# A change to a kernel

A Trainium2 kernel in raw Bass. Each change is traced through the code before it is run; then its result is given, and at the end why.

## The inputs

From the reference program:

~~~python
kernel_name = 'mk_gnn_ffn_d2_gnn_r8_08fe4e'
~~~

The reference program's inputs, by name, type and shape:

~~~text
x: float32 [6250, 256]
src: int32 [106250]
dst: int32 [106250]
edge_attr_64: float32 [106250, 64]
edge_weight: float32 [106250]
L0_gnn_W_edge: float32 [64, 256]
L0_gnn_W_rel: float32 [256, 256]
L0_gnn_b_rel: float32 [256]
L0_gnn_W_root: float32 [256, 256]
L0_gnn_gamma: float32 [256]
L0_gnn_beta: float32 [256]
L0_gnn_W_res: float32 [256, 256]
L0_ffn_Wg: float32 [256, 8]
L0_ffn_bg: float32 [8]
L0_ffn_W1: float32 [8, 256, 512]
L0_ffn_b1: float32 [8, 512]
L0_ffn_W2: float32 [8, 512, 256]
L0_ffn_b2: float32 [8, 256]
L1_gnn_W: float32 [256, 256]
L1_gnn_b: float32 [256]
L1_gnn_W1: float32 [256, 256]
L1_gnn_b1: float32 [256]
L1_gnn_W2: float32 [256, 256]
L1_gnn_b2: float32 [256]
L1_ffn_W1: float32 [256, 1024]
L1_ffn_b1: float32 [1024]
L1_ffn_Wg: float32 [1024, 8]
L1_ffn_bg: float32 [8]
L1_ffn_Wd: float32 [8, 1024, 256]
L1_ffn_bd: float32 [8, 256]
~~~

## The kernel

This version passes the check below. Parts that the changes do not touch are left out, as marked.

~~~python
from contextlib import ExitStack
import numpy as np
import concourse.bass as bass
from concourse import mybir
FP32 = mybir.dt.float32
BF16 = mybir.dt.bfloat16
I32 = mybir.dt.int32
ALU = mybir.AluOpType
ACT = mybir.ActivationFunctionType
AX = mybir.AxisListType
EngineType = mybir.EngineType
P = 128
D = 256
KD = D // P
NODES = 6250
TILES = -(-NODES // P)
NODES_PAD = TILES * P
SLOTS = TILES + 1
EDGES = 106250
COLS = 832
EDGES_PAD = COLS * P
ATTR = 64
UNROLL = 16
SLOT = 4
STEPS = -(-(EDGES // P + TILES) // UNROLL) * UNROLL
# ... lines 26 to 31 left out
GROUP = 7
GROUPS = TILES // GROUP
# ... lines 34 to 40 left out
REC0 = 2
# ... lines 42 to 57 left out
class Core:
    def __init__(self, nc, ctx):
        self.nc, self.ctx, self.live = nc, ctx, []
    def sb(self, ctx, name, shape, dt):
        return ctx.enter_context(self.nc.sbuf_tensor(name, shape, dt))
    def ps(self, ctx, name, shape, dt=FP32):
        return ctx.enter_context(self.nc.psum_tensor(name, shape, dt))
    def sem(self, name):
        s = self.nc.alloc_semaphore(name=name)
        self.live.append(s)
        return s
# ... lines 69 to 74 left out
def phase(f):
# ... lines 76 to 82 left out
class At:
    def __init__(self, step, u, i, n):
        self.step, self.u, self.i, self.n = step, u, i, n
# ... lines 86 to 103 left out
def rows_pass(c, name, x_in, ys=None, place=None, top=0, prob=None, x_out=None, norm=None, beside=None):
    nc = c.nc
    with ExitStack() as ctx:
        x = c.sb(ctx, name + "_x", [P, 2, GROUP, D], FP32)
        passed = c.sem(name + "_passed")
        loaded = [c.sem(f"{name}_loaded{u}") for u in range(2)]
        if ys is not None:
            r = c.sb(ctx, name + "_r", [P, 2, top, GROUP, D], FP32)
            z = c.sb(ctx, name + "_z", [P, 2, GROUP, D], FP32)
            at = c.sb(ctx, name + "_at", [P, 2, GROUP, top], I32)
# ... lines 114 to 117 left out
            added = c.sem(name + "_added")
# ... lines 119 to 136 left out
        block = ctx.enter_context(nc.Block())
# ... lines 138 to 140 left out
        def _(sp):
            def body(g, u):
                if old(g, 2):
                    sp.wait_ge(normed if ys is None else added, g - 1)
                sp.dma_start(x[:, u], tiles_view(x_in)[bass.ds(g, 1)].rearrange("o p a d -> p (o a) d")).then_inc(loaded[u], 16)
            pairs(sp, GROUPS, body)
        if ys is not None:
            @block.gpsimd
            def _(pool):
                def body(g, u):
# ... lines 151 to 155 left out
                    for t in range(GROUP):
                        for k in range(top):
                            pool.indirect_dma_start(
                                out=r[:, u, k, t], out_offset=None, in_=ys,
                                in_offset=bass.IndirectOffsetOnAxis(ap=at[:, u, t, k:k + 1], axis=0)).then_inc(got[u], 16)
                pairs(pool, GROUPS, body)
        @block.vector
        def _(dve):
            def body(g, u):
                if ys is not None:
# ... lines 166 to 180 left out
                    rows = z
                else:
                    dve.wait_ge(loaded[u], (g // 2) * 16 + 16)
                    rows = x
# ... lines 185 to 240 left out
            def _(pe):
                def body(g, u):
                    pe.wait_ge(normed, g + 1)
                    for a in range(GROUP):
                        if old(g, 1):
                            pe.wait_ge(copied, g * GROUP + (a + 1 - GROUP))
                        for k in range(KD):
                            last = nc.tensor.transpose(pt[a][:, k], y[:, u, a, k * P:(k + 1) * P], ident[:])
                        last.then_inc(turned, 1)
                pairs(pe, GROUPS, body)
@phase
def finish_graph(c, name, x_in, z_t, w, ident, mv, x_out, xn_t=None, scale=None, shift=None, b_row=None, beside=None):
    nc = c.nc
    first = xn_t is not None
    with ExitStack() as ctx:
# ... lines 256 to 262 left out
        loaded = [c.sem(f"{name}_loaded{u}") for u in range(SLOT)]
# ... lines 264 to 268 left out
        added = c.sem(name + "_added")
        stats = c.sem(name + "_stats")
        passed = c.sem(name + "_passed")
        block = ctx.enter_context(nc.Block())
# ... lines 273 to 275 left out
        def _(sp):
            def body(at):
                if now := at(0):
                    t, v, i = now
                    if old(t, SLOT):
                        sp.wait_ge(added, t - (SLOT - 1))
                    sp.dma_start(x[:, v], tile_rows(x_in, t)).then_inc(loaded[v], 16)
            pipeline(sp, TILES, 1, body)
# ... lines 284 to 335 left out
        def _(dve):
            def body(at):
# ... lines 338 to 350 left out
                if now := at(3):
# ... lines 352 to 359 left out
                    nc.vector.tensor_tensor(y[:, v], a, po[v % 2][:].rearrange("p k n -> p (k n)"), ALU.add).then_inc(added, 1)
                if now := at(4):
                    t, v, i = now
                    dve.wait_ge(added, t + 1)
                    dve.sem_inc(passed, 1)
                    nc.vector.bn_stats(st[:, bass.ds(t, 1)].rearrange("p o s -> p (o s)"), y[:, v]).then_inc(stats, 1)
# ... lines 366 to 370 left out
def gate_pass(c, name, x_in, mv, eps, xn, scores, ident, wg, bg_row, w1=None, b1=None, beside=None):
# ... lines 372 to 374 left out
    with ExitStack() as ctx:
# ... lines 376 to 387 left out
        loaded = [c.sem(f"{name}_loaded{u}") for u in range(SLOT)]
# ... lines 389 to 396 left out
        passed = c.sem(name + "_passed")
        block = ctx.enter_context(nc.Block())
# ... lines 399 to 401 left out
        def _(sp):
            def body(at):
                if now := at(0):
                    t, v, i = now
                    if old(t, SLOT):
                        sp.wait_ge(normed, t - (SLOT - 1))
                    sp.dma_start(x[:, v], tile_rows(x_in, t)).then_inc(loaded[v], 16)
                if now := at(2):
                    t, v, i = now
                    sp.wait_ge(normed, t + 1)
                    sp.dma_start(tile_rows(xn, t), y[:, v]).then_inc(stored[v], 16)
            pipeline(sp, TILES, 3, body)
            for v in range(SLOT):
                sp.wait_ge(stored[v], 16 * ((TILES + SLOT - 1 - v) // SLOT))
        @block.vector
        def _(dve):
# ... lines 418 to 420 left out
            def body(at):
                if now := at(1):
                    t, v, i = now
                    dve.wait_ge(loaded[v], i * 16 + 16)
# ... lines 425 to 427 left out
                    nc.vector.tensor_scalar(y[:, v], x[:, v], mv[:, bass.ds(t, 1), 0], rs[:, bass.ds(t, 1)],
                                            ALU.subtract, ALU.mult).then_inc(normed, 1)
                if now := at(2):
                    t, v, i = now
                    dve.wait_ge(turned, t + 1)
                    if old(t, SLOT):
                        dve.wait_ge(hidden, t * 2 - (SLOT * 2 - 2)) if hidden_layer else dve.wait_ge(gated, t - (SLOT - 1))
                        dve.sem_inc(passed, 1)
                    nc.vector.tensor_copy(x_t[:, v], pt[v % 2][:]).then_inc(copied, 1)
                if now := at(4):
                    t, v, i = now
                    dve.wait_ge(gated, t + 1)
                    nc.vector.tensor_tensor(scores[:, bass.ds(t, 1)].rearrange("p o e -> p (o e)"), pg[v % 2][:, 0:EXPERTS],
                                            bg_row[:], ALU.add).then_inc(kept, 1)
# ... lines 442 to 493 left out
class Prefetch:
    def __init__(self, c, name, items):
        self.items, self.sem = items, c.nc.alloc_semaphore(name=name + "_fetched")
    def start(self, block):
        @block.sync
        def _(sp):
            for tile, src in self.items:
                sp.dma_start(tile, src).then_inc(self.sem, 16)
    def finish(self, block):
        @block.scalar
        def _(act):
            act.wait_ge(self.sem, 16 * len(self.items))
@phase
def tile_ids(c, src_flat, dst_flat, ids_src, ids_dst, rec0, posrec, src_cols, dst_cols, ew_cols, beside):
    nc = c.nc
    with ExitStack() as ctx:
        s_i = c.sb(ctx, "ids_s", [P, COLS], I32)
        d_i = c.sb(ctx, "ids_d", [P, COLS], I32)
        t_i = c.sb(ctx, "ids_t", [P, 2, COLS], I32)
        t_b = c.sb(ctx, "ids_b", [P, 2, COLS], BF16)
        r0 = c.sb(ctx, "ids_r0", [P, COLS, REC0], I32)
        sc = c.sb(ctx, "ids_sc", [P, COLS], I32)
        dc = c.sb(ctx, "ids_dc", [P, COLS], I32)
        ec = c.sb(ctx, "ids_ec", [P, COLS], FP32)
        loaded = c.sem("ids_loaded")
# ... lines 519 to 522 left out
        block = ctx.enter_context(nc.Block())
        @block.sync
        def _(sp):
            sp.dma_start(s_i[:], src_flat.rearrange("(p j) -> p j", p=P)).then_inc(loaded, 16)
            sp.dma_start(d_i[:], dst_flat.rearrange("(p j) -> p j", p=P)).then_inc(loaded, 16)
# ... lines 528 to 532 left out
            sp.dma_start(ids_dst.rearrange("(p j) -> p j", p=P), t_b[:, 1]).then_inc(stored, 16)
            sp.wait_ge(made, 2)
            sp.dma_start(rec0.rearrange("(p j) w -> p (j w)", p=P), r0[:].rearrange("p j w -> p (j w)")).then_inc(stored, 16)
# ... lines 536 to 538 left out
        def _(dve):
            dve.wait_ge(loaded, 32)
            nc.vector.tensor_scalar(t_i[:, 0], s_i[:], 7, None, ALU.arith_shift_right)
            nc.vector.tensor_scalar(t_i[:, 1], d_i[:], 7, None, ALU.arith_shift_right).then_inc(shifted, 1)
            dve.wait_ge(shifted, 1)
            nc.vector.tensor_copy(t_b[:], t_i[:]).then_inc(made, 1)
            nc.vector.tensor_scalar(r0[:, :, 0], s_i[:], NODES_PAD - 1, None, ALU.min)
            nc.vector.tensor_copy(r0[:, :, 1].bitcast(FP32), d_i[:]).then_inc(made, 1)
            dve.wait_ge(loaded_cols, 48)
            nc.vector.tensor_copy(posrec[:, :, 1].bitcast(FP32), sc[:])
            nc.vector.tensor_scalar(posrec[:, :, 2], dc[:], NODES_PAD - 1, None, ALU.min)
# ... lines 550 to 556 stand in the diff
        hit = c.sb(ctx, name + "_hit", [P, 2, RANK_LEN], BF16)
        part = c.sb(ctx, name + "_part", [P, RANK_BLOCKS], FP32)
        cnt = c.sb(ctx, name + "_cnt", [P, 1], FP32)
        small = c.sb(ctx, name + "_small", [P, 8], FP32)
        small_i = c.sb(ctx, name + "_small_i", [P, 2], I32)
        ge = c.sb(ctx, name + "_ge", [P, STEPS], FP32)
        rows = c.sb(ctx, name + "_rows", [1, 2, STEPS], FP32)
        pm = c.ps(ctx, name + "_pm", [P, 512])
        pt = [c.ps(ctx, f"{name}_pt{i}", [1, 512]) for i in range(4)]
        loaded = [c.sem(f"{name}_loaded{u}") for u in range(2)]
        counted = c.sem(name + "_counted")
        small_done = c.sem(name + "_small_done")
        product = c.sem(name + "_product")
        table = c.sem(name + "_table")
        passed = c.sem(name + "_passed")
        bucket, fold, before, lower, diff, ones, steps = (consts[k] for k in (
# ... lines 573 to 578 stand in the diff
                if not (static(k) and k < 2):
                    sp.wait_ge(counted, k - 1)
                for h in range(HALVES):
                    sp.dma_start(ids_b[h * 64:h * 64 + 64, u],
                                 ids_h[h:h + 1, bass.ds(k * RANK_LEN, RANK_LEN)].broadcast_to([64, RANK_LEN])).then_inc(loaded[u], 16)
            pairs(sp, RANK_BLOCKS, body)
        @block.vector
        def _(dve):
            def body(k, u):
                dve.wait_ge(loaded[u], (k // 2) * 32 + 32)
                if not (static(k) and k < 2):
                    dve.wait_ge(counted, k - 1)
                nc.vector.tensor_scalar(hit[:, u], ids_b[:, u], bucket[:, 0:1], 0.0, ALU.is_equal, ALU.add,
                                        accum_out=part[:, bass.ds(k, 1)]).then_inc(counted, 1)
            pairs(dve, RANK_BLOCKS, body)
            dve.wait_ge(counted, RANK_BLOCKS)
            nc.vector.reduce_sum(cnt[:], part[:], AX.X).then_inc(small_done, 1)
            dve.wait_ge(product, 1)
            nc.vector.tensor_copy(small[:, 0:2], pm[:, 0:2]).then_inc(small_done, 1)
            nc.vector.tensor_scalar(base[:], pm[:, 0:1], -1.0, None, ALU.add)
            dve.wait_ge(small_done, 2)
            nc.vector.tensor_scalar(small_i[:, 0:1], small[:, 1:2], float(P - 1), None, ALU.add).then_inc(small_done, 1)
            dve.wait_ge(small_done, 3)
            nc.vector.tensor_scalar(small_i[:, 1:2], small_i[:, 0:1], 7, None, ALU.arith_shift_right).then_inc(small_done, 1)
# ... lines 603 to 607 left out
            nc.vector.scalar_tensor_tensor(small[:, 4:5], small[:, 3:4], -float(P), small[:, 0:1],
                                           ALU.mult, ALU.add).then_inc(small_done, 1)
# ... lines 610 to 613 left out
            for i in range(2):
                s = slice(i * (STEPS // 2), (i + 1) * (STEPS // 2))
                nc.vector.scalar_tensor_tensor(rows[:, 0, s], steps[0:1, s], float(P), pt[i][:, 0:STEPS // 2],
                                               ALU.mult, ALU.add)
                last = nc.vector.tensor_scalar(rows[:, 1, s], pt[2 + i][:, 0:STEPS // 2], -1.0, None, ALU.add)
            last.then_inc(small_done, 1)
            dve.wait_ge(small_done, 9)
            nc.vector.tensor_scalar(tab[:, 0], rows[:, 0], float(EDGES_PAD - P), None, ALU.min)
            nc.vector.tensor_scalar(tab[:, 1], rows[:, 1], float(P), None, ALU.mult).then_inc(table, 1)
        @block.tensor
        def _(pe):
# ... lines 625 to 629 left out
            pe.wait_ge(small_done, 7)
            nc.tensor.matmul(pm[:, 3:4], diff[:], small[:, 4:5], start=True, stop=True).then_inc(product, 1)
            pe.wait_ge(small_done, 8)
            for i in range(2):
                s = slice(i * (STEPS // 2), (i + 1) * (STEPS // 2))
                nc.tensor.matmul(pt[i][:, 0:STEPS // 2], small[0:SLOTS, 5:6], ge[0:SLOTS, s], start=True, stop=True)
# ... lines 636 to 641 stand in the diff
    B = 3
    cuts = [(s, min(512, RANK_LEN - s)) for s in range(0, RANK_LEN, 512)]
    rows8 = COLS // 8
    with ExitStack() as ctx:
        ids_b = c.sb(ctx, name + "_ids", [P, B, RANK_LEN], BF16)
        hit = c.sb(ctx, name + "_hit", [P, RANK_LEN], BF16)
        run = c.sb(ctx, name + "_run", [P, 2, RANK_LEN], FP32)
# ... lines 649 to 652 left out
        pp = [c.ps(ctx, f"{name}_pp{u}", [HALVES, 512]) for u in range(4)]
        pt = [c.ps(ctx, f"{name}_pt{u}", [P, 4, P]) for u in range(2)]
        loaded = [c.sem(f"{name}_loaded{u}") for u in range(B)]
# ... lines 656 to 659 left out
        summed = c.sem(name + "_summed")
# ... lines 661 to 664 left out
        bucket, halves = consts["bucket"], consts["halves"]
        ids_h = ids.rearrange("(h n) -> h n", h=HALVES)
        flat_h = pos_flat.rearrange("(h n) -> h n", h=HALVES)
        nk = len(cuts)
        block = ctx.enter_context(nc.Block())
        @block.sync
        def _(sp):
            for k in range(RANK_BLOCKS):
                if k >= B:
                    sp.wait_ge(hits, k - (B - 1))
                for h in range(HALVES):
                    sp.dma_start(ids_b[h * 64:h * 64 + 64, k % B],
                                 ids_h[h:h + 1, k * RANK_LEN:(k + 1) * RANK_LEN].broadcast_to([64, RANK_LEN])).then_inc(loaded[k % B], 16)
            for u in range(2):
                sp.wait_ge(stored[u], 16 * (RANK_BLOCKS // 2))
            sp.dma_start(by_col[:], pos_flat.rearrange("(b r p) -> r b p", b=8, p=P)).then_inc(reloaded, 16)
        @block.vector
        def _(dve):
            nc.vector.memset(unit[:], 1.0).then_inc(unit_set, 1)
            dve.wait_ge(unit_set, 1)
            for k in range(RANK_BLOCKS):
                u = k % 2
                dve.wait_ge(loaded[k % B], 16 * HALVES * (k // B + 1))
                if k >= 1:
                    dve.wait_ge(placed, k)
                nc.vector.tensor_scalar(hit[:], ids_b[:, k % B], bucket[:, 0:1], None, ALU.is_equal).then_inc(hits, 1)
# ... lines 691 to 694 left out
                nc.vector.tensor_tensor_scan(run[:, u], unit[:], hit[:], start, ALU.mult, ALU.add).then_inc(scanned, 1)
                dve.wait_ge(scanned, k + 1)
                if k >= 2:
                    dve.wait_ge(summed, (k - 1) * nk)
                nc.vector.tensor_tensor(place[:, u], run[:, u], hit[:], ALU.mult).then_inc(placed, 1)
# ... lines 700 to 704 left out
        def _(pe):
            for k in range(RANK_BLOCKS):
                pe.wait_ge(placed, k + 1)
                for n, (s, m) in enumerate(cuts):
                    if k * nk + n >= 4:
                        pe.wait_ge(kept, k * nk + n - 3)
                    nc.tensor.matmul(pp[(k * nk + n) % 4][:, 0:m], halves[:], place[:, k % 2, s:s + m],
                                     start=True, stop=True).then_inc(summed, 1)
# ... lines 713 to 718 left out
        def _(act):
            for k in range(RANK_BLOCKS):
                u = k % 2
                if k >= 2:
                    act.wait_ge(stored[u], 16 * (k // 2))
                for n, (s, m) in enumerate(cuts):
                    act.wait_ge(summed, k * nk + n + 1)
                    nc.scalar.activation(flat[:, u, s:s + m], pp[(k * nk + n) % 4][:, 0:m], ACT.Copy).then_inc(kept, 1)
                act.wait_ge(kept, (k + 1) * nk)
                act.dma_start(flat_h[:, k * RANK_LEN:(k + 1) * RANK_LEN], flat[:, u]).then_inc(stored[u], 16)
        beside(block)
@phase
def aggregate_edges(c, name, table, rec, rec_words, tab, node_ids, agg_t, attr_t=None, w_edge=None, beside=None):
    nc = c.nc
    U = UNROLL
    with ExitStack() as ctx:
        with_attr = attr_t is not None
        rb = c.sb(ctx, name + "_rec", [P, U, rec_words], I32)
        rows = c.sb(ctx, name + "_rows", [P, U, D], FP32)
        pick = c.sb(ctx, name + "_pick", [P, U, P], FP32)
        msg = rows
        if with_attr:
            at = c.sb(ctx, name + "_attr", [ATTR, U, P], FP32)
            pe_edge = [c.ps(ctx, f"{name}_pe{u}", [P, 512]) for u in range(2)]
            got_at = [c.sem(f"{name}_got_at{u}") for u in range(U)]
            edge_done = [c.sem(f"{name}_edge_done{u}") for u in range(U)]
            msg_done = [c.sem(f"{name}_msg_done{u}") for u in range(U)]
        else:
            picked = [c.sem(f"{name}_picked{u}") for u in range(U)]
        pa = [c.ps(ctx, f"{name}_pa{u}", [P, KD, P]) for u in range(2)]
        got_rec = [c.sem(f"{name}_got_rec{u}") for u in range(U)]
        got_rows = [c.sem(f"{name}_got_rows{u}") for u in range(U)]
        summed = [c.sem(f"{name}_summed{u}") for u in range(U)]
        added = [c.sem(f"{name}_added{u}") for u in range(U)]
        zeroed = c.sem(name + "_zeroed")
        passed = c.sem(name + "_passed")
        block = ctx.enter_context(nc.Block())
        if beside is not None:
            beside(block)
        def wait_steps_before(eng, sem, u, i, back):
            if u >= back:
                eng.wait_ge(sem[u - back], i + 1)
            elif not static(i):
                eng.wait_ge(sem[u - back + U], i * 1)
        def numbers(engine, row, s0, top):
            return nc.values_load_multi_w_load_instructions(
                tab[0:1, row, bass.ds(s0, 4)], engines=(engine,), min_val=0, max_val=top,
                skip_runtime_bounds_check_because="the table is clamped to this range when it is made")[1]
        @block.sync
        def _(sp):
            def body(s0, i):
                for u in range(U):
                    if u % 4 == 0:
                        start = numbers(EngineType.SP, 0, s0 + u, EDGES_PAD - P)
                    wait_steps_before(sp, summed, u, i, U)
                    sp.dma_start(rb[:, u], rec[bass.ds(start[u % 4], P), :]).then_inc(got_rec[u], 16)
            unrolled(sp, STEPS, body)
        if with_attr:
            @block.scalar
            def _(act):
                def body(s0, i):
                    for u in range(U):
                        if u % 4 == 0:
                            start = numbers(EngineType.Activation, 0, s0 + u, EDGES_PAD - P)
                        wait_steps_before(act, summed, u, i, U)
                        act.dma_start(at[:, u], attr_t[:, bass.ds(start[u % 4], P)]).then_inc(got_at[u], 16)
                unrolled(act, STEPS, body)
        @block.gpsimd
        def _(pool):
            row_word = 0 if with_attr else 1
            def body(s0, i):
                for u in range(U):
                    wait_steps_before(pool, summed, u, i, U)
                    if not static(i):
                        pool.sem_inc(passed, 1)
                    pool.wait_ge(got_rec[u], i * 16 + 16)
                    pool.sem_inc(passed, 1)
                    pool.indirect_dma_start(
                        out=rows[:, u], out_offset=None, in_=table,
                        in_offset=bass.IndirectOffsetOnAxis(ap=rb[:, u, row_word:row_word + 1], axis=0),
                    ).then_inc(got_rows[u], 16)
            unrolled(pool, STEPS, body)
        @block.vector
        def _(dve):
            nc.vector.memset(agg_t[:] if with_attr else agg_t[:, :, NODES_PAD:], 0.0).then_inc(zeroed, 1)
            dve.wait_ge(zeroed, 1)
            def front(u, i, shift):
                dve.wait_ge(got_rec[u], i * 16 + 16)
                wait_steps_before(dve, summed, u, i, U)
                if with_attr:
                    nc.vector.tensor_scalar(pick[:, u], node_ids[:, bass.ds(shift, P)], rb[:, u, 1:2].bitcast(FP32),
                                            None, ALU.is_equal)
                    dve.wait_ge(got_rows[u], i * 16 + 16)
                    dve.wait_ge(edge_done[u], i + 1)
                    nc.vector.tensor_tensor(msg[:, u], rows[:, u], pe_edge[u % 2][:, 0:D], ALU.mult).then_inc(msg_done[u], 1)
                else:
                    nc.vector.tensor_scalar(pick[:, u], node_ids[:, bass.ds(shift, P)], rb[:, u, 0:1].bitcast(FP32),
                                            rb[:, u, 2:3].bitcast(FP32), ALU.is_equal, ALU.mult).then_inc(picked[u], 1)
            def back(u, i, shift):
                dve.wait_ge(summed[u], i + 1)
                wait_steps_before(dve, added, u, i, 1)
                at_tile = agg_t[:, :, bass.ds(shift, P)]
                nc.vector.tensor_tensor(at_tile, at_tile, pa[u % 2][:], ALU.add).then_inc(added[u], 1)
            def body(s0, i):
                shifts = []
                for u in range(U):
                    if u % 4 == 0:
                        shifts += numbers(EngineType.DVE, 1, s0 + u, TILES * P)
                    front(u, i, shifts[u])
                    if u:
                        back(u - 1, i, shifts[u - 1])
                back(U - 1, i, shifts[-1])
            unrolled(dve, STEPS, body)
        @block.tensor
        def _(pe):
            def edge(u, i):
                pe.wait_ge(got_at[u], i * 16 + 16)
                wait_steps_before(pe, msg_done, u, i, 2)
                nc.tensor.matmul(pe_edge[u % 2][:, 0:D], at[:, u], w_edge[:], start=True, stop=True).then_inc(edge_done[u], 1)
# ... lines 838 to 848 left out
            def body(s0, i):
                for u in range(U):
                    if with_attr:
                        edge(u, i)
                        if u:
                            add_up(u - 1, i)
                    else:
                        add_up(u, i)
                if with_attr:
                    add_up(U - 1, i)
            unrolled(pe, STEPS, body)
@phase
def first_dense(c, agg_t, xn_t, w_rel, w_root, b_rel, gamma, beta, eps, scale, shift, beside=None):
    nc = c.nc
    with ExitStack() as ctx:
# ... lines 864 to 871 left out
        passed = c.sem("fd_passed")
# ... lines 873 to 875 left out
        block = ctx.enter_context(nc.Block())
# ... lines 877 to 879 left out
        def _(pe):
            def body(g, u):
                if not (static(g) and g < 2):
                    pe.wait_ge(relued, g * 2 - 2)
                for m in range(KD):
                    steps = [(w, x, k) for w, x in ((w_rel, agg_t), (w_root, xn_t)) for k in range(KD)]
                    for n, (w, x, k) in enumerate(steps):
                        last = nc.tensor.matmul(ph[u][m][:, 0:WIDE], w[:, k, m * P:(m + 1) * P],
                                                x[:, k, bass.ds(g * WIDE, WIDE)], start=n == 0, stop=n == len(steps) - 1)
                last.then_inc(multiplied, 1)
            pairs(pe, WIDES, body)
        @block.scalar
        def _(act):
            def body(g, u):
                act.wait_ge(multiplied, g + 1)
                act.sem_inc(passed, 1)
                for m in range(KD):
                    nc.scalar.activation(agg_t[:, m, bass.ds(g * WIDE, WIDE)], ph[u][m][:, 0:WIDE], ACT.Relu,
                                         bias=b_rel[:, m:m + 1]).then_inc(relued, 1)
            pairs(act, WIDES, body)
            act.wait_ge(small, 1)
            nc.scalar.activation(sd[:], mv[:, :, 1], ACT.Sqrt, bias=eps[:, 0:1]).then_inc(root, 1)
# ... lines 902 to 921 left out
class RecordScatter:
    def __init__(self, c, ctx, posrec, rec1):
        self.c, self.posrec, self.rec1 = c, posrec, rec1
        self.stage = c.sb(ctx, "sr_stage", [P, 2, UNROLL, 1 + REC1], I32)
        self.at = 0
    def part(self, block, name, groups):
# ... lines 928 to 934 left out
        passed = c.sem(name + "_sr_passed")
# ... lines 936 to 982 left out
        block = ctx.enter_context(nc.Block())
# ... lines 984 to 988 left out
            nc.vector.tensor_copy(lo_ids[:], consts["node_ids"][:, 0:P])
            nc.vector.tensor_copy(hi_ids[:], consts["node_ids"][:, 0:TILES])
# ... lines 991 to 996 left out
            def body(g, u):
                if not (static(g) and g < 2):
                    dve.wait_ge(multiplied, g - 1)
                j = bass.ds(g * UNROLL, UNROLL)
                nc.vector.tensor_tensor(lo[:, u], lo_ids[:].unsqueeze(1).broadcast_to([P, UNROLL, P]),
                                        hl[:, 1, j].unsqueeze(2).broadcast_to([P, UNROLL, P]), ALU.is_equal)
                nc.vector.tensor_tensor(hi[:, u], hi_ids[:].unsqueeze(1).broadcast_to([P, UNROLL, TILES]),
                                        hl[:, 0, j].unsqueeze(2).broadcast_to([P, UNROLL, TILES]), ALU.is_equal).then_inc(made, 1)
                dve.wait_ge(made, g + 1)
                nc.vector.tensor_tensor(hw[:, u], hi[:, u], ew[:, j].unsqueeze(2).broadcast_to([P, UNROLL, TILES]),
                                        ALU.mult).then_inc(weighted, 1)
# ... lines 1008 to 1020 left out
        def _(act):
            act.wait_ge(small, 2)
            nc.scalar.activation(sd[:], deg[:, 1], ACT.Sqrt).then_inc(root, 1)
            act.wait_ge(small, 4)
            act.dma_start(dinv_row.rearrange("(t p) -> t p", p=P), by_tile[:]).then_inc(stored, 16)
            act.wait_ge(stored, 16)
        @block.tensor
        def _(pe):
            def body(g, u):
                pe.wait_ge(weighted, g + 1)
                for j in range(UNROLL):
                    last = nc.tensor.matmul(pd[0:TILES, 0:P], hw[:, u, j], lo[:, u, j],
                                            start=static(g) and g == 0 and j == 0, stop=False, skip_group_check=True)
                last.then_inc(multiplied, 1)
            pairs(pe, COLS // UNROLL, body)
            pe.wait_ge(small, 4)
            nc.tensor.transpose(pt[:, 0:TILES], by_tile[:], ident[0:TILES, 0:TILES]).then_inc(multiplied, 1)
@phase
def second_dense(c, agg_t, dinv_b, w, b, w1, b1):
    nc = c.nc
    with ExitStack() as ctx:
# ... lines 1042 to 1048 left out
        passed = c.sem("sd_passed")
        block = ctx.enter_context(nc.Block())
        @block.vector
        def _(dve):
            def body(g, u):
                n = bass.ds(g * WIDE, WIDE)
                nc.vector.tensor_tensor(agg_t[:, :, n], agg_t[:, :, n],
                                        dinv_b[:, n].unsqueeze(1).broadcast_to([P, KD, WIDE]), ALU.mult).then_inc(scaled, 1)
            pairs(dve, WIDES, body)
# ... lines 1058 to 1078 left out
        def _(act):
            def body(g, u):
                act.wait_ge(first, g + 1)
                if not (static(g) and g < 1):
                    act.wait_ge(second, g)
                for m in range(KD):
                    nc.scalar.activation(h7[:, m], ph[0][m][:, 0:WIDE], ACT.Identity, bias=b[:, m:m + 1]).then_inc(h7_done, 1)
                act.wait_ge(second, g + 1)
                act.sem_inc(passed, 1)
                for m in range(KD):
                    nc.scalar.activation(agg_t[:, m, bass.ds(g * WIDE, WIDE)], ph[1][m][:, 0:WIDE], ACT.Relu,
                                         bias=b1[:, m:m + 1]).then_inc(out_done, 1)
            pairs(act, WIDES, body)
@phase
def choose(c, name, scores, top, chunks, consts, place, expert, prob=None, beside=None):
    nc = c.nc
    E = EXPERTS
    with ExitStack() as ctx:
# ... lines 1097 to 1108 left out
        pick = c.sb(ctx, name + "_pick", [P, 3, TILES], FP32)
# ... lines 1110 to 1112 left out
        done = c.sem(name + "_done")
        counted = c.sem(name + "_counted")
        raised = c.sem(name + "_raised")
        block = ctx.enter_context(nc.Block())
# ... lines 1117 to 1119 left out
        def _(act):
            if prob is not None:
                act.wait_ge(done, 2)
                nc.scalar.activation(probs[:, 1], probs[:, 0], ACT.Exp).then_inc(raised, 1)
# ... lines 1124 to 1177 left out
                last = nc.vector.tensor_scalar(ge[:, e], consts["node_ids"][0:1, 0:chunks], n_f[0:1, 2, e:e + 1], None, ALU.is_ge)
# ... lines 1179 to 1182 left out
        def _(pe):
            pe.wait_ge(done, (6 if prob is not None else 1) + 3)
            m = mask[:].rearrange("p t e -> p (t e)")
            nc.tensor.matmul(pk[:, 0:TILES * E], consts["earlier"][:], m, start=True, stop=True)
            nc.tensor.matmul(pn[:, 0:TILES * E], consts["ones"][:], m, start=True, stop=True).then_inc(counted, 1)
@phase
def dispatch(c, name, xn, place, top, xs, beside=None):
    nc = c.nc
    with ExitStack() as ctx:
        x = c.sb(ctx, name + "_x", [P, 2, GROUP, D], FP32)
        at = c.sb(ctx, name + "_at", [P, 2, GROUP, top], I32)
        loaded = [c.sem(f"{name}_loaded{u}") for u in range(2)]
        gone = [c.sem(f"{name}_gone{u}") for u in range(2)]
        staged = c.sem(name + "_staged")
        passed = c.sem(name + "_passed")
        block = ctx.enter_context(nc.Block())
# ... lines 1199 to 1202 left out
        def _(sp):
            def body(g, u):
                if not (static(g) and g < 2):
                    sp.wait_ge(gone[u], (g // 2) * per)
                sp.dma_start(x[:, u], tiles_view(xn)[bass.ds(g, 1)].rearrange("o p a d -> p (o a) d")).then_inc(loaded[u], 16)
            pairs(sp, GROUPS, body)
        @block.gpsimd
        def _(pool):
            def body(g, u):
                if old(g, 2):
                    pool.wait_ge(gone[u], (g // 2) * per)
                    pool.sem_inc(passed, 1)
                pool.tensor_copy(at[:, u], place[:, bass.ds(g * GROUP, GROUP)]).then_inc(staged, 1)
                pool.wait_ge(loaded[u], (g // 2) * 16 + 16)
                pool.sem_inc(passed, 1)
                pool.wait_ge(staged, g + 1)
                pool.sem_inc(passed, 1)
                for t in range(GROUP):
                    for k in range(top):
                        pool.indirect_dma_start(
                            out=xs, out_offset=bass.IndirectOffsetOnAxis(ap=at[:, u, t, k:k + 1], axis=0),
                            in_=x[:, u, t], in_offset=None).then_inc(gone[u], 16)
            pairs(pool, GROUPS, body)
            pool.wait_ge(gone[0], per * ((GROUPS + 1) // 2))
            pool.wait_ge(gone[1], per * (GROUPS // 2))
@phase
def experts(c, name, xs, ys, chunks, expert, ident, hid, w1, b1, w2, b2, beside=None):
# ... lines 1230 to 1233 left out
    with ExitStack() as ctx:
# ... lines 1235 to 1241 left out
        loaded = [c.sem(f"{name}_loaded{u}") for u in range(2)]
# ... lines 1243 to 1249 left out
        passed = c.sem(name + "_passed")
# ... lines 1251 to 1253 left out
        block = ctx.enter_context(nc.Block())
# ... lines 1255 to 1269 left out
        def _(sp):
            def body(n, u):
                if old(n, 2):
                    sp.wait_ge(x_turned, n - 1)
                sp.dma_start(x[:, u], xs[bass.ds(n * P, P), :]).then_inc(loaded[u], 16)
            pairs(sp, chunks, body)
        @block.tensor
        def _(pe):
            def body(s, u):
                if runs(s):
                    pe.wait_ge(loaded[u], (s // 2) * 16 + 16)
# ... lines 1281 to 1312 left out
        def _(act):
            def body(s, u):
# ... lines 1315 to 1325 left out
                if runs(n):
                    act.wait_ge(out_done, n + 1)
                    act.sem_inc(passed, 1)
                    act.dma_start(ys[bass.ds(n * P, P), :], y[:, v]).then_inc(stored[v], 16)
# ... lines 1330 to 1333 left out
        def _(dve):
            def body(s, u):
                if runs(s):
                    if own:
                        e = number(dve, s)
                        if old(s, 2):
                            dve.wait_ge(active, s * nh + (nh - 2 * nh))
                            dve.sem_inc(passed, 1)
                        nc.vector.tensor_copy(w_own[:, u], w1[:, bass.ds(e, 1)].rearrange("p o n -> p (o n)")).then_inc(fetched, 1)
# ... lines 1343 to 1347 left out
                if runs(n):
# ... lines 1349 to 1352 left out
                    nc.vector.tensor_tensor(y[:, v], po[v][:, 0:D], b2[:, bass.ds(e, 1)].rearrange("p o n -> p (o n)"),
                                            ALU.add).then_inc(out_done, 1)
            stages(dve, body)
@phase
def load_all(c, name, items):
    nc = c.nc
    loaded = c.sem(name + "_loaded")
    with ExitStack() as ctx:
        block = ctx.enter_context(nc.Block())
        @block.sync
        def _(sp):
            for tile, src in items:
                sp.dma_start(tile, src).then_inc(loaded, 16)
            sp.wait_ge(loaded, 16 * len(items))
def const_arrays():
# ... lines 1368 to 1370 left out
    return {
        "bucket": tile[:, None].astype(f),
        "fold": (tile[:, None] == q[None, :]).astype(f),
        "before": ((tile[:, None] < tile[None, :]) | ((tile[:, None] == tile[None, :]) & (half[:, None] < half[None, :]))).astype(f),
# ... lines 1375 to 1377 left out
        "node_ids": np.arange(SLOTS * P, dtype=f)[None, :],
# ... lines 1379 to 1389 left out
def program(nc, a, out):
    with ExitStack() as ctx:
        c = Core(nc, ctx)
        rows = {k: c.dram(k, [NODES_PAD, D], FP32) for k in ("xn0", "x1", "xn1", "x2", "y2", "x3", "xn3")}
        ids_src = c.dram("ids_src", [EDGES_PAD], BF16)
        ids_dst = c.dram("ids_dst", [EDGES_PAD], BF16)
        rec0 = c.dram("rec0", [EDGES_PAD, REC0], I32)
        rec1 = c.dram("rec1", [EDGES_PAD, REC1], I32)
        dinv_row = c.dram("dinv_row", [NODES_PAD], FP32)
        pos_flat = c.dram("pos_flat", [EDGES_PAD], FP32)
        xs = [c.dram(f"xs{i}", [n * P, D], FP32) for i, n in enumerate((CHUNKS0, CHUNKS1))]
        ys = [c.dram(f"ys{i}", [n * P, D], FP32) for i, n in enumerate((CHUNKS0, CHUNKS1))]
        ident = c.sb(ctx, "ident", [P, P], FP32)
        eps = c.sb(ctx, "eps", [P, 1], FP32)
        ones = c.sb(ctx, "ones", [P, P], FP32)
        halves = c.sb(ctx, "halves", [P, HALVES], FP32)
        bucket = c.sb(ctx, "bucket", [P, 1], FP32)
        earlier = c.sb(ctx, "earlier", [P, P], FP32)
        node_ids = c.sb(ctx, "node_ids", [P, SLOTS * P], FP32)
# ... lines 1409 to 1414 stand in the diff
        consts = {"ident": ident, "ones": ones, "halves": halves, "bucket": bucket, "earlier": earlier, "node_ids": node_ids}
        set_const = c.sem("set_const")
        posrec = c.sb(ctx, "posrec", [P, COLS, 1 + REC1], I32)
        with ExitStack() as ctx_c:
            for k, n in (("fold", P), ("before", P), ("lower", P), ("diff", P), ("steps", STEPS)):
                consts[k] = c.sb(ctx_c, k, [P, n], FP32)
            widths = {"steps": STEPS, "node_ids": SLOTS * P}
            load_all(c, "const", [(consts[k][:], a[k].broadcast_to([P, widths[k]]) if k in widths else a[k])
                                  for k in ("ident", "halves", "bucket", "earlier", "node_ids", "fold", "before", "lower",
                                            "diff", "steps")])
            zeros = c.sb(ctx_c, "zeros", [P, CHUNKS0 * D // 4], FP32)
            with nc.Block() as block:
                @block.vector
                def _(dve):
                    nc.vector.memset(ones[:], 1.0).then_inc(set_const, 1)
                    nc.vector.memset(eps[:], EPS).then_inc(set_const, 1)
                    nc.vector.memset(zeros[:], 0.0).then_inc(set_const, 1)
                    dve.wait_ge(set_const, 3)
            filling = Prefetch(c, "fill", [(xs[i].rearrange("(p r) d -> p (r d)", p=P)[:, j * n * D // 4:(j + 1) * n * D // 4],
                                            zeros[:, 0:n * D // 4])
# ... lines 1435 to 1441 stand in the diff
        degrees(c, posrec, dinv, dinv_row, ident, consts, beside=lambda b: scatter.part(b, "dg", 13))
        with ExitStack() as ctx_g:
            agg_t = c.sb(ctx_g, "agg_t", [P, KD, SLOTS * P], FP32)
            xn_t = c.sb(ctx_g, "xn_t", [P, KD, NODES_PAD], FP32)
            rows_pass(c, "ln0", a["x"], norm=(eps, None, rows["xn0"], xn_t, ident), beside=lambda b: scatter.part(b, "ln0", 3))
            with ExitStack() as ctx_w:
# ... lines 1448 to 1453 stand in the diff
            shift = c.sb(ctx_g, "bn_shift", [P, KD], FP32)
            load_all(c, "l0d", [(w["w_rel"][:], weights_view(a["L0_gnn_W_rel"])), (w["w_root"][:], weights_view(a["L0_gnn_W_root"])),
                                (w["w_res"][:], weights_view(a["L0_gnn_W_res"])), (v["b_rel"][:], a["L0_gnn_b_rel"]),
                                (v["gamma"][:], a["L0_gnn_gamma"]), (v["beta"][:], a["L0_gnn_beta"])])
            first_dense(c, agg_t, xn_t, w["w_rel"], w["w_root"], v["b_rel"], v["gamma"], v["beta"], eps, scale, shift,
                        beside=lambda b: scatter.part(b, "fd", 5))
            finish_graph(c, "o0", a["x"], agg_t, w["w_res"], ident, mv, rows["x1"], xn_t, scale, shift,
                         beside=lambda b: scatter.part(b, "o0", 7))
        with ExitStack() as ctx_f:
            place = place0
            expert = c.sb(ctx_f, "expert0", [1, CHUNKS0], I32)
# ... lines 1465 to 1467 left out
            gate_pass(c, "g0", rows["x1"], mv, eps, rows["xn1"], scores, ident, wg, bg,
                      beside=lambda b: scatter.part(b, "g0", 4))
            w1 = c.sb(ctx_f, "w1_0", [P, EXPERTS, KD * HID0 + HID0 // P], FP32)
            w2 = c.sb(ctx_f, "w2_0", [P, EXPERTS, HID0 // P, D], FP32)
            b2 = c.sb(ctx_f, "b2_0", [P, EXPERTS, D], FP32)
# ... lines 1473 to 1478 left out
            choose(c, "c0", scores, TOP0, CHUNKS0, consts, place, expert, beside=while_choosing)
            dispatch(c, "d0", rows["xn1"], place, TOP0, xs[0], beside=fetch.finish)
            experts(c, "x0", xs[0], ys[0], CHUNKS0, expert, ident, HID0, w1, None, w2, b2,
                    beside=lambda b: scatter.part(b, "x0", COLS))
        with ExitStack() as ctx_g:
            agg_t = c.sb(ctx_g, "agg_t2", [P, KD, SLOTS * P], FP32)
            rows_pass(c, "m0", rows["x1"], ys[0], place0, TOP0, x_out=rows["x2"], norm=(eps, dinv, rows["y2"], agg_t, ident))
            w = {k: c.sb(ctx_g, "s" + k, [P, KD, D], FP32) for k in ("W", "W1", "W2")}
            v = {k: c.sb(ctx_g, "s" + k, [P, KD], FP32) for k in ("b", "b1")}
            b2 = c.sb(ctx_g, "sb2", [P, D], FP32)
# ... lines 1489 to 1515 left out
def kernel(**inputs):
# ... lines 1517 to 1520 left out
    x, src, dst = arrays.pop("x"), arrays.pop("src"), arrays.pop("dst")
# ... lines 1522 to 1541 left out
~~~

## The check

Each version is built for the chip and then run in the instruction-level simulator with its race detector on. The run must end, and the outputs must be finite and agree with the reference within bounds. A version can fail by a data race, a semaphore race, a deadlock, NaN or inf, wrong values, a read of memory that it has not written, or a refusal by the build. The simulator fills memory that was never written with NaN and refuses most reads of bytes that still belong to an earlier tile.

## Change 1, to the kernel above

~~~diff
--- before.py
+++ after.py
@@ -550,7 +550,7 @@
             nc.vector.tensor_copy(posrec[:, :, 3], ec[:].bitcast(I32))
             nc.vector.memset(posrec[:, :, 4], 0)
 @phase
-def count(c, name, ids, consts, tab, base):
+def count(c, name, ids, consts, tab, base, beside=None):
     nc = c.nc
     with ExitStack() as ctx:
         ids_b = c.sb(ctx, name + "_ids", [P, 2, RANK_LEN], BF16)
@@ -573,6 +573,8 @@
             "bucket", "fold", "before", "lower", "diff", "ones", "steps"))
         ids_h = ids.rearrange("(h n) -> h n", h=HALVES)
         block = ctx.enter_context(nc.Block())
+        if beside is not None:
+            beside(block)
         @block.sync
         def _(sp):
             def body(k, u):
@@ -636,6 +638,126 @@
                 last = nc.tensor.matmul(pt[2 + i][:, 0:STEPS // 2], ones[0:SLOTS, 0:1], ge[0:SLOTS, s],
                                         start=True, stop=True)
             last.then_inc(product, 1)
+class OrderCheck:
+    def __init__(self, c, ctx, dst_flat, ones, unsorted):
+        self.c, self.dst_flat, self.ones, self.unsorted = c, dst_flat, ones, unsorted
+        self.ids = c.sb(ctx, "oc_ids", [P, 2, COLS], I32)
+        self.tile_ids = c.sb(ctx, "oc_tile_ids", [P, 2, COLS], I32)
+        self.falls = c.sb(ctx, "oc_falls", [P, COLS], FP32)
+        self.most = c.sb(ctx, "oc_most", [P, 1], FP32)
+        self.p = c.ps(ctx, "oc_p", [1, 512])
+    def beside(self, block):
+        nc, ids, tile_ids, falls = self.c.nc, self.ids, self.tile_ids, self.falls
+        loaded = self.c.sem("oc_loaded")
+        done = self.c.sem("oc_done")
+        summed = self.c.sem("oc_summed")
+        behind = (P - 1) * COLS
+        @block.gpsimd
+        def _(pool):
+            pool.dma_start(ids[:, 0], self.dst_flat.rearrange("(p j) -> p j", p=P)).then_inc(loaded, 16)
+            pool.dma_start(ids[0:P - 1, 1], self.dst_flat[1:1 + behind].rearrange("(p j) -> p j", j=COLS)).then_inc(loaded, 16)
+            pool.dma_start(ids[P - 1:P, 1, 0:COLS - 1], self.dst_flat[1 + behind:].rearrange("(o j) -> o j", o=1)).then_inc(loaded, 16)
+        @block.vector
+        def _(dve):
+            dve.wait_ge(loaded, 48)
+            nc.vector.tensor_scalar(tile_ids[:, 0], ids[:, 0], 7, None, ALU.arith_shift_right)
+            nc.vector.tensor_scalar(tile_ids[0:P - 1, 1, COLS - 1:], ids[0:P - 1, 1, COLS - 1:], 7, None, ALU.arith_shift_right)
+            nc.vector.tensor_scalar(tile_ids[:, 1, 0:COLS - 1], ids[:, 1, 0:COLS - 1], 7, None, ALU.arith_shift_right)
+            nc.vector.memset(falls[:], 0.0).then_inc(done, 1)
+            dve.wait_ge(done, 1)
+            nc.vector.tensor_tensor(falls[:, 0:COLS - 1], tile_ids[:, 0, 0:COLS - 1], tile_ids[:, 1, 0:COLS - 1], ALU.is_gt)
+            nc.vector.tensor_tensor(falls[0:P - 1, COLS - 1:], tile_ids[0:P - 1, 0, COLS - 1:], tile_ids[0:P - 1, 1, COLS - 1:],
+                                    ALU.is_gt).then_inc(done, 1)
+            dve.wait_ge(done, 2)
+            nc.vector.reduce_sum(self.most[:], falls[:], AX.X).then_inc(done, 1)
+            dve.wait_ge(summed, 1)
+            nc.vector.tensor_copy(self.unsorted[:], self.p[:, 0:1]).then_inc(done, 1)
+            dve.wait_ge(done, 4)
+        @block.tensor
+        def _(pe):
+            pe.wait_ge(done, 3)
+            nc.tensor.matmul(self.p[:, 0:1], self.most[:], self.ones[:, 0:1], start=True, stop=True).then_inc(summed, 1)
+@phase
+def aggregate_any_order(c, name, table, rec, unsorted, node_ids, agg_t, attr_t, w_edge):
+    nc = c.nc
+    with ExitStack() as ctx:
+        rb = c.sb(ctx, name + "_rec", [P, REC0], I32)
+        at = c.sb(ctx, name + "_attr", [ATTR, P], FP32)
+        rows = c.sb(ctx, name + "_rows", [P, D], FP32)
+        msg = c.sb(ctx, name + "_msg", [P, D], FP32)
+        pick = c.sb(ctx, name + "_pick", [P, GROUP, P], FP32)
+        pe_edge = c.ps(ctx, name + "_pe", [P, 512])
+        pa = [c.ps(ctx, f"{name}_pa{n}", [P, 2, KD, P]) for n in range((GROUP + 1) // 2)]
+        got_rec = c.sem(name + "_got_rec")
+        got_at = c.sem(name + "_got_at")
+        got_rows = c.sem(name + "_got_rows")
+        edge_done = c.sem(name + "_edge_done")
+        msg_done = c.sem(name + "_msg_done")
+        picked = c.sem(name + "_picked")
+        summed = c.sem(name + "_summed")
+        added = c.sem(name + "_added")
+        passed = c.sem(name + "_passed")
+        block = ctx.enter_context(nc.Block())
+        def general(engine, eng, body):
+            flag = nc.values_load_multi_w_load_instructions(
+                unsorted[0:1, 0:1], engines=(engine,), min_val=0, max_val=EDGES_PAD,
+                skip_runtime_bounds_check_because="it is a count of edges")[1][0]
+            with eng.If(flag):
+                if engine == EngineType.DVE:
+                    nc.vector.memset(agg_t[:], 0.0).then_inc(added, 1)
+                    eng.wait_ge(added, 1)
+                with eng.Fori(0, COLS) as n:
+                    body(n)
+        @block.sync
+        def _(sp):
+            def body(n):
+                sp.wait_ge(added, n * GROUPS + 1)
+                sp.dma_start(rb[:], rec[bass.ds(n * P, P), :]).then_inc(got_rec, 16)
+                sp.dma_start(at[:], attr_t[:, bass.ds(n * P, P)]).then_inc(got_at, 16)
+            general(EngineType.SP, sp, body)
+        @block.gpsimd
+        def _(pool):
+            def body(n):
+                pool.wait_ge(got_rec, n * 16 + 16)
+                pool.sem_inc(passed, 1)
+                pool.indirect_dma_start(out=rows[:], out_offset=None, in_=table,
+                                        in_offset=bass.IndirectOffsetOnAxis(ap=rb[:, 0:1], axis=0)).then_inc(got_rows, 16)
+            general(EngineType.Pool, pool, body)
+        @block.vector
+        def _(dve):
+            def body(n):
+                dve.wait_ge(got_rec, n * 16 + 16)
+                dve.wait_ge(got_rows, n * 16 + 16)
+                dve.wait_ge(edge_done, n + 1)
+                nc.vector.tensor_tensor(msg[:], rows[:], pe_edge[:, 0:D], ALU.mult).then_inc(msg_done, 1)
+                for g in range(GROUPS):
+                    for a in range(GROUP):
+                        t = g * GROUP + a
+                        last = nc.vector.tensor_scalar(pick[:, a], node_ids[:, t * P:(t + 1) * P], rb[:, 1:2].bitcast(FP32), None,
+                                                       ALU.is_equal)
+                    last.then_inc(picked, 1)
+                    dve.wait_ge(summed, n * GROUPS + (g + 1))
+                    for a in range(GROUP):
+                        t = g * GROUP + a
+                        at_tile = agg_t[:, :, t * P:(t + 1) * P]
+                        last = nc.vector.tensor_tensor(at_tile, at_tile, pa[a // 2][:, a % 2], ALU.add)
+                    last.then_inc(added, 1)
+                    dve.wait_ge(added, n * GROUPS + (g + 2))
+            general(EngineType.DVE, dve, body)
+        @block.tensor
+        def _(pe):
+            def body(n):
+                pe.wait_ge(got_at, n * 16 + 16)
+                nc.tensor.matmul(pe_edge[:, 0:D], at[:], w_edge[:], start=True, stop=True).then_inc(edge_done, 1)
+                pe.wait_ge(msg_done, n + 1)
+                for g in range(GROUPS):
+                    pe.wait_ge(picked, n * GROUPS + (g + 1))
+                    for a in range(GROUP):
+                        for k in range(KD):
+                            last = nc.tensor.matmul(pa[a // 2][:, a % 2, k], msg[:, k * P:(k + 1) * P], pick[:, a],
+                                                    start=True, stop=True)
+                    last.then_inc(summed, 1)
+            general(EngineType.PE, pe, body)
 @phase
 def rank(c, name, ids, consts, base, posrec, ident, pos_flat, beside):
     nc = c.nc
@@ -1409,6 +1531,7 @@
         dinv = c.sb(ctx, "dinv", [P, TILES], FP32)
         base = [c.sb(ctx, f"base{i}", [P, 1], FP32) for i in range(2)]
         tab = [c.sb(ctx, f"tab{i}", [1, 2, STEPS], I32) for i in range(2)]
+        unsorted = c.sb(ctx, "unsorted", [1, 1], I32)
         scores = c.sb(ctx, "scores", [P, TILES, EXPERTS], FP32)
         mv = c.sb(ctx, "mv", [P, TILES, 2], FP32)
         place0 = c.sb(ctx, "place0", [P, TILES, TOP0], I32)
@@ -1435,7 +1558,9 @@
                                            for i, n in enumerate((CHUNKS0, CHUNKS1)) for j in range(4)])
             tile_ids(c, a["src"], a["dst"], ids_src, ids_dst, rec0, posrec, a["src_cols"], a["dst_cols"], a["ew_cols"],
                      beside=filling.start)
-            count(c, "cd", ids_dst, consts, tab[0], base[0])
+            with ExitStack() as ctx_o:
+                check = OrderCheck(c, ctx_o, a["dst"], ones, unsorted)
+                count(c, "cd", ids_dst, consts, tab[0], base[0], beside=check.beside)
             count(c, "cs", ids_src, consts, tab[1], base[1])
             rank(c, "rk", ids_src, consts, base[1], posrec, ident, pos_flat, beside=filling.finish)
         scatter = RecordScatter(c, ctx, posrec, rec1)
@@ -1448,6 +1573,7 @@
                 w_edge = c.sb(ctx_w, "w_edge", [ATTR, D], FP32)
                 load_all(c, "l0e", [(w_edge[:], a["L0_gnn_W_edge"])])
                 aggregate_edges(c, "e0", rows["xn0"], rec0, REC0, tab[0], node_ids, agg_t, a["attr_t"], w_edge)
+                aggregate_any_order(c, "eu", rows["xn0"], rec0, unsorted, node_ids, agg_t, a["attr_t"], w_edge)
             w = {k: c.sb(ctx_g, k, [P, KD, D], FP32) for k in ("w_rel", "w_root", "w_res")}
             v = {k: c.sb(ctx_g, k, [P, KD], FP32) for k in ("b_rel", "gamma", "beta")}
             scale = c.sb(ctx_g, "bn_scale", [P, KD], FP32)
~~~

### Trace

1. The diff, hunk by hunk.
   - `count` takes `beside` and calls it right after opening its block.
   - `OrderCheck` adds SBUF `oc_ids`, `oc_tile_ids`, `oc_falls`, `oc_most`, PSUM `oc_p`, semaphores `oc_loaded`, `oc_done`, `oc_summed`, and bodies on Pool, DVE and PE.
   - `aggregate_any_order` adds a phase with its own buffers, PSUM `pe_edge` and four `pa` tensors, nine semaphores, and an `If` around a `Fori` on four engines.
   - `program` adds `unsorted` [1,1] I32, wraps the first `count` in `ctx_o`, and calls `aggregate_any_order` after `aggregate_edges`.

2. Do the loads of `oc_ids` cover what is read? COLS is 832 and EDGES_PAD is 106496. `behind` is 127*832 = 105664. Row 0 takes the whole array. Row 1 on partitions 0..126 takes elements 1..105664, so `ids[p,1,j]` is `dst[p*832+j+1]`. The third DMA takes 105665..106495, which is 831 elements, exactly `0:COLS-1` of partition 127. The only cell never written is `ids[127,1,831]`. The shifts read `ids[0:P-1, 1, COLS-1:]` and `ids[:, 1, 0:COLS-1]`; neither touches it. The comparisons use the same two regions of `tile_ids`. No unwritten byte is read.

3. Could `loaded` be met early? Three DMAs of 16 give 48, and the wait is for 48, the full sum, so all three have landed. Their destinations are disjoint.

4. DVE hazards in `OrderCheck`. Three shifts, then `memset(falls)` increments `done` to 1, and `dve.wait_ge(done, 1)` stands before the comparisons. The VectorE queue is strict FIFO according to the Trainium skill's PSUM page, but that page's order is not by itself a data fence; the wait on the last instruction's completion supplies it for the shifts in front. The two comparisons write disjoint columns; the second raises `done` to 2, and `reduce_sum` waits for 2. PE waits for 3 and then reads `most`. DVE waits for `summed` 1, copies to `unsorted`, and waits for 4. Each threshold of `done` has one writer, DVE, in order.

5. Operand legality. The matmul has stationary `most` [128,1], moving `ones[:,0:1]` and output [1,1] at partition 0. `ones` was set under `set_const` before this block. `tensor_copy` reads PSUM on DVE and writes int32 to SBUF. The pairs of SBUF inputs both start at partition 0, so the quadrant hang of the Trainium skill's VectorE page does not arise. Partition slices `0:P-1` start at 0. The single-row slice at 127 is used only by a DMA.

6. Does the added body deadlock with `count`? The beside bodies come first: DVE waits on Pool's loads, then on PE's first instruction, which waits only on DVE's `done`. `count`'s SP fills at most two slots and waits on `counted`, which DVE raises later. PE's own `count` work follows `summed`. No cycle.

7. Space in `count`. PSUM holds `pm`, four `pt` and `oc_p`: 6 banks of 8. SBUF grows by 6656 + 6656 + 3328 + 4 = 16644 bytes. The following `rank` phase, with the same outer tensors, holds three id slots against two and two fp32 runs of RANK_LEN besides; `count`'s full sum needs RANK_LEN and CHUNKS0, which are left out, so the total stays unformed.

8. Is the source for the flag ready? `unsorted` is written in `count` and guarded by `done` 4 before the block ends. Each of the four engines loads it in a later block. It is written as an integer count and loaded with bounds 0..EDGES_PAD.

9. Which branch will run? `aggregate_edges` consumes contiguous records per tile from counts, which yields right sums only for edges grouped by tile, and the previous version passes. A zero of falls is therefore expected, with the padding values in unseen lines. All four engines read the same flag, so they skip or enter together. A zero leaves `agg_t` as `aggregate_edges` made it.

10. If entered, do the counts match? TILES 49, GROUP 7, GROUPS 7. The memset raises `added` to 1. Trip n=0: SP waits 1. Group g=0: `picked` 1, `summed` 1, `added` 2, and DVE waits for 0*7+0+2 = 2. At g=6 the wait is 8. Trip n=1: SP waits 8. Middle n=400: SP waits 2801, group 3 waits `added` 2805. Last n=831: SP waits 5818, and the last DVE wait is 5817+8 = 5825, equal to 1+832*7. Exact.

11. Buffer reuse when entered. `rb` is overwritten after `added` 7n+1, which follows all picks and the `got_rows` wait, so Pool's index read is over. `at` is overwritten after DVE has waited on `edge_done`. `pe_edge` is rewritten by PE after `msg_done` of the previous trip. `msg` is rewritten after DVE's wait on the seventh `summed`. `pick` of group g+1 is written after `summed` g+1. `pa` is rewritten after `picked`, which stands behind `dve.wait_ge(added, ...)`, so the adds have completed. Every collision of PE with DVE on a bank is closed by those waits.

12. PSUM and accumulation. `pa[n]` is 2*2*128*4 = 2048 bytes, one bank; four of them plus `pe_edge` give 5 banks. Each matmul is a complete group of its own, with `start=True` and disjoint columns; clearing bits keeps the data, as the Trainium skill's PSUM page states. Group member a=6 uses `pa[3][:, 0]`; slot 1 is never read.

13. Space beside `agg_t` and `xn_t`: `rows`, `msg`, `pick`, `at` and `rb` come to 1024+1024+3584+512+8 bytes, below what `aggregate_edges` holds in the same context (16 KiB of rows alone). Closed.

14. Does `If` accept a bare register value, and can `Fori` nest in it? The helper lines that build loops are left out, and the Trainium skill does not say. This leaves a small build risk, not a fault shown on the page.

15. Weighing: every access and threshold closes in both branches. The riskiest new access is the partly filled `oc_ids[:, 1]`, closed by the split shift over `0:P-1` and `0:COLS-1`. The general branch should be skipped on the drawn inputs. The forecast is a pass, with residual doubt on the control-flow calls and unseen padding.

Verdict before the run: it passes the check (chance of passing: 83 in 100).

### Result

The version passed the check.

## Why change 1 passed

A near version failed with a data race:

~~~text
RaceCondition: Single-core race (core 0)
WRITE(oc_tile_ids) without proper synchronization with prior op WRITE(oc_tile_ids) which is DVE instruction #14, but this WRITE is only synchronized with DVE instructions through #12.
Prior Instruction I-181 : DVE TensorScalarPtr out=[dt.int32@oc_tile_ids_set+832:[[1664, 127], [1, 832]]] in=[dt.int32@oc_ids_set+832:[[1664, 127], [1, 832]], 7] op0=AluOpType.arith_shift_right reverse0=False op1=AluOpType.bypass reverse1=False apply_transpose=False is_tensor_scalar_addr=False is_scalar_tensor_tensor=False is_tensor_tensor_scan=False negate_second_output=False 
[cut]
~~~

From that version to this one:

~~~diff
--- before.py
+++ after.py
@@ -662,5 +662,5 @@
             dve.wait_ge(loaded, 48)
             nc.vector.tensor_scalar(tile_ids[:, 0], ids[:, 0], 7, None, ALU.arith_shift_right)
-            nc.vector.tensor_scalar(tile_ids[0:P - 1, 1], ids[0:P - 1, 1], 7, None, ALU.arith_shift_right)
+            nc.vector.tensor_scalar(tile_ids[0:P - 1, 1, COLS - 1:], ids[0:P - 1, 1, COLS - 1:], 7, None, ALU.arith_shift_right)
             nc.vector.tensor_scalar(tile_ids[:, 1, 0:COLS - 1], ids[:, 1, 0:COLS - 1], 7, None, ALU.arith_shift_right)
             nc.vector.memset(falls[:], 0.0).then_inc(done, 1)
~~~

The fragile place is the unsynchronised run of shifts into `tile_ids` in `OrderCheck.beside`. The three shifts follow `dve.wait_ge(loaded, 48)` with no semaphore between them, so they are safe only if their outputs are disjoint.

In this version the first writes `tile_ids[:, 0]`. The second writes `tile_ids[0:P - 1, 1, COLS - 1:]`, which is column 831 on partitions 0 to 126. The third writes `tile_ids[:, 1, 0:COLS - 1]`, which is columns 0 to 830. No byte is written twice.

The near version's second shift wrote `tile_ids[0:P - 1, 1]`. Its message prints that output as `oc_tile_ids_set+832:[[1664, 127], [1, 832]]`, all 832 columns. The third shift then rewrote 831 of them on the same 127 partitions. The message names DVE instruction #14 as the earlier write, while the later one was synchronised only through #12. The cut text does not print the later write, but the third shift is the only write of `tile_ids` behind the second one.

The rule comes from the message: on DVE, same-engine order alone does not order two overlapping writes. Later reads are covered: the memset's increment with `dve.wait_ge(done, 1)` precedes the comparisons, which also read only written cells. Both overlapping writes would store the same shifted values, so harm on a chip is doubtful and was not run.

The trace in hindsight. The forecast was right. Step 2 came closest to the deciding place: it listed the two regions read by the shifts and used them to show that no unwritten byte is read. Step 4 covered the order of the shifts before the comparisons through `done`, but never asked whether the shifts overlap one another, which is where the near version failed. The pass settles the doubt of step 14 about the build accepting `If` around `Fori`. Step 9 rested on padding values in left-out lines, and the pass does not show which branch ran. Step 7 left the full sum unformed, and the build accepted the space.

To carry over. When a change adds several writes to one tile on one engine with no wait between them, intersect their partition and column ranges pairwise, as well as checking the waits before later reads.
